# A change to a kernel

A Trainium2 kernel in Tile for eight cores. Each change is traced through the code before it is run; then its result is given, and at the end why.

## The inputs

From the reference program:

~~~python
kernel_name = 'mk_sandwich_d1_jaxref_r4_3895c6'
_drawn_inputs = setup_float32
def setup_float32(seed: int=0):
    np.random.seed(seed)
    _w = jnp.asarray
    def _L0_attn_setup():
        import jax, jax.numpy as jnp
        import numpy as np
        import math
        B, S, D = (4, 512, 256)
        H = 16
        HD = D // H
        DL = 64
        LAMBDA_DECAY = 0.01
        key = jax.random.key(0)
        ks = jax.random.split(key, 8)
        sc = lambda fan_in: 1.0 / math.sqrt(fan_in)
        return {'x': jax.random.normal(ks[0], (B, S, D), dtype=jnp.float32), 'W_q': jax.random.normal(ks[1], (D, D), dtype=jnp.float32) * sc(D), 'W_k': jax.random.normal(ks[2], (D, D), dtype=jnp.float32) * sc(D), 'W_v': jax.random.normal(ks[3], (D, D), dtype=jnp.float32) * sc(D), 'W_o': jax.random.normal(ks[4], (D, D), dtype=jnp.float32) * sc(D), 'W_down_kv': jax.random.normal(ks[5], (D, DL), dtype=jnp.float32) * sc(D), 'W_up_k': jax.random.normal(ks[6], (DL, D), dtype=jnp.float32) * sc(DL), 'W_up_v': jax.random.normal(ks[7], (DL, D), dtype=jnp.float32) * sc(DL)}
    _L0_attn_in = _L0_attn_setup()
    def _L0_ffn_setup():
        import jax, jax.numpy as jnp
        import numpy as np
        HIDDEN = 256
        N_ROUTED = 16
        N_SHARED = 2
        TOP_K = 2
        MID_R = HIDDEN // 4
        MID_S = HIDDEN // 2
        key = jax.random.key(0)
        ks = jax.random.split(key, 8)
        s = 0.02
        return {'x': jax.random.normal(ks[0], (2, 256, HIDDEN), dtype=jnp.float32), 'router_w': jax.random.normal(ks[1], (HIDDEN, N_ROUTED), dtype=jnp.float32) * s, 'wg_r': jax.random.normal(ks[2], (N_ROUTED, HIDDEN, MID_R), dtype=jnp.float32) * s, 'wu_r': jax.random.normal(ks[3], (N_ROUTED, HIDDEN, MID_R), dtype=jnp.float32) * s, 'wd_r': jax.random.normal(ks[4], (N_ROUTED, MID_R, HIDDEN), dtype=jnp.float32) * s, 'wg_s': jax.random.normal(ks[5], (N_SHARED, HIDDEN, MID_S), dtype=jnp.float32) * s, 'wu_s': jax.random.normal(ks[6], (N_SHARED, HIDDEN, MID_S), dtype=jnp.float32) * s, 'wd_s': jax.random.normal(ks[7], (N_SHARED, MID_S, HIDDEN), dtype=jnp.float32) * s}
    _L0_ffn_in = _L0_ffn_setup()
    _d = {'L0_attn_x': _L0_attn_in['x'], 'L0_attn_W_q': _L0_attn_in['W_q'], 'L0_attn_W_k': _L0_attn_in['W_k'], 'L0_attn_W_v': _L0_attn_in['W_v'], 'L0_attn_W_o': _L0_attn_in['W_o'], 'L0_attn_W_down_kv': _L0_attn_in['W_down_kv'], 'L0_attn_W_up_k': _L0_attn_in['W_up_k'], 'L0_attn_W_up_v': _L0_attn_in['W_up_v'], 'L0_ffn_router_w': _L0_ffn_in['router_w'], 'L0_ffn_wg_r': _L0_ffn_in['wg_r'], 'L0_ffn_wu_r': _L0_ffn_in['wu_r'], 'L0_ffn_wd_r': _L0_ffn_in['wd_r'], 'L0_ffn_wg_s': _L0_ffn_in['wg_s'], 'L0_ffn_wu_s': _L0_ffn_in['wu_s'], 'L0_ffn_wd_s': _L0_ffn_in['wd_s']}
    _x0 = _d['L0_attn_x']
    _d['L0_attn_x'] = jax.random.normal(jax.random.fold_in(jax.random.key(0), 1), (2, 2048, 256), dtype=_x0.dtype)
    del _x0
    return _d
def setup_float32(seed=0):
    import zlib
    import numpy as np
    out = dict(_drawn_inputs(seed))
    spreads = {}
    factors = {}
    for name, (base, spread) in spreads.items():
        noise = np.random.default_rng([zlib.crc32(name.encode()), seed]).standard_normal(out[name].shape)
        drawn = base * np.exp(spread * noise) if base else spread * noise
        out[name] = jnp.asarray(drawn.astype(out[name].dtype))
    for name, factor in factors.items():
        out[name] = (out[name] * factor).astype(out[name].dtype)
    return out
def setup_inputs():
    return {k: jnp.asarray(v).astype(jnp.bfloat16) for k, v in setup_float32(0).items()}
~~~

## The kernel

This version passes the check below.

~~~python
import math
from contextlib import ExitStack
import ml_dtypes
import numpy as np
import concourse.bass as bass
from concourse import mybir
F32 = mybir.dt.float32
BF = mybir.dt.bfloat16
U32 = mybir.dt.uint32
ALU = mybir.AluOpType
ACTF = mybir.ActivationFunctionType
AX = mybir.AxisListType
LAM = 0.01
EPS = 1e-5
def input_shard_spec():
    return {"L0_attn_x": ("core_a", None, None)}
def _tables():
    t = np.zeros((4, 128, 12), np.float32)
    lq = math.log(1.0 / 16.0)
    for c in range(4):
        for p in range(128):
            before = p % 32 < 16
            row = [-LAM, lq] if before else [LAM, -LAM * 511 + lq]
            row += [LAM, -LAM * 511] if before else [-LAM, 0.0]
            row += [math.exp(LAM * 511) if before else 0.0, 0.0 if before else math.exp(LAM * 511)]
            for r in (1, 2, 3):
                if c + r < 4:
                    row.append(0.0 if before else math.exp(-LAM * (512 * r - 511)))
                else:
                    row.append(math.exp(-LAM * (512 * (4 - r) - 511)) if before else 0.0)
            t[c, p, : len(row)] = row
    return t
def kernel(tc, ins, outs):
    nc = tc.nc
    np_bf = ml_dtypes.bfloat16
    x = ins["L0_attn_x"]
    out = outs[0]
    tab_d = nc.inline_tensor(_tables(), name="facs")
    ident_d = nc.inline_tensor(np.eye(128).astype(np_bf), name="ident_bf")
    identf_d = nc.inline_tensor(np.eye(128).astype(np.float32), name="ident_f32")
    jj, ii = np.meshgrid(np.arange(128), np.arange(128), indexing="ij")
    dm_d = nc.inline_tensor(np.exp(-2 * LAM * np.maximum(jj - ii, 0)).astype(np.float32), name="dmat")
    sel = np.zeros((16, 8, 128), np.float32)
    for m in range(8):
        sel[2 * m, m, :64] = 1
        sel[2 * m + 1, m, 64:] = 1
    sel_d = nc.inline_tensor(sel.reshape(16, 1024).astype(np_bf), name="selmat")
    with ExitStack() as es:
        wp = es.enter_context(tc.sbuf_pool(name="wp", bufs=1))
        sb = es.enter_context(tc.sbuf_pool(name="sb", bufs=2))
        pp = es.enter_context(tc.sbuf_pool(name="pp", bufs=4))
        pa = es.enter_context(tc.psum_pool(name="pa", bufs=1))
        def W(shape, dt, name):
            return wp.tile(shape, dt, name=name)
        xs = [W([128, 4, 256], BF, f"x{r}") for r in range(4)]
        pid = nc.sync.partition_id()
        def load_x(r):
            nc.sync.dma_start(
                out=xs[r][:],
                in_=x[0, bass.ds(((pid + r) % 4) * 512, 512), :].rearrange("(a p) d -> p a d", p=128),
            )
        wk = W([128, 2, 256], BF, "wk")
        wv = W([128, 2, 256], BF, "wv")
        wq = W([128, 2, 256], BF, "wq")
        wd = W([128, 2, 64], BF, "wd")
        wuk = W([64, 256], BF, "wuk")
        wuv = W([64, 256], BF, "wuv")
        ident = W([128, 128], BF, "ident")
        identf = W([128, 128], F32, "identf")
        tab = W([128, 12], F32, "tab")
        dm = W([128, 1, 128], F32, "dm")
        load_x(0)
        nc.scalar.dma_start(out=wk[:], in_=ins["L0_attn_W_k"][:, :].rearrange("(k p) d -> p k d", p=128))
        nc.scalar.dma_start(out=wv[:], in_=ins["L0_attn_W_v"][:, :].rearrange("(k p) d -> p k d", p=128))
        nc.scalar.dma_start(out=ident[:], in_=ident_d[:, :])
        nc.sync.dma_start(
            out=tab[:], in_=tab_d[bass.ds(pid % 4, 1), :, :].rearrange("a p f -> p (a f)")
        )
        nc.scalar.dma_start(out=wd[:], in_=ins["L0_attn_W_down_kv"][:, :].rearrange("(k p) d -> p k d", p=128))
        nc.scalar.dma_start(out=wq[:], in_=ins["L0_attn_W_q"][:, :].rearrange("(k p) d -> p k d", p=128))
        nc.sync.dma_start(out=wuk[:], in_=ins["L0_attn_W_up_k"][:, :])
        nc.sync.dma_start(out=wuv[:], in_=ins["L0_attn_W_up_v"][:, :])
        load_x(1)
        nc.sync.dma_start(out=dm[:, 0, :], in_=dm_d[:, :])
        load_x(2)
        load_x(3)
        wo = W([128, 2, 256], BF, "wo")
        rw = W([128, 2, 16], BF, "rw")
        wg = W([128, 2, 1280], BF, "wg")
        wu = W([128, 2, 1280], BF, "wu")
        wdn = W([128, 10, 256], BF, "wdn")
        selt = W([16, 1024], BF, "selt")
        nc.sync.dma_start(out=identf[:], in_=identf_d[:, :])
        nc.sync.dma_start(out=wo[:], in_=ins["L0_attn_W_o"][:, :].rearrange("(k p) n -> p k n", p=128))
        nc.sync.dma_start(out=rw[:], in_=ins["L0_ffn_router_w"][:, :].rearrange("(k p) e -> p k e", p=128))
        for dst, r_, s_ in ((wg, "L0_ffn_wg_r", "L0_ffn_wg_s"), (wu, "L0_ffn_wu_r", "L0_ffn_wu_s")):
            for k in range(2):
                nc.sync.dma_start(
                    out=dst[:, k, 0:1024].rearrange("p (e m) -> p e m", m=64),
                    in_=ins[r_][:, k * 128 : (k + 1) * 128, :].rearrange("e p m -> p e m"),
                )
                nc.sync.dma_start(
                    out=dst[:, k, 1024:1280].rearrange("p (e m) -> p e m", m=128),
                    in_=ins[s_][:, k * 128 : (k + 1) * 128, :].rearrange("e p m -> p e m"),
                )
        nc.sync.dma_start(
            out=wdn[:, 0:8, :],
            in_=ins["L0_ffn_wd_r"][:, :, :].rearrange("e m d -> (e m) d").rearrange("(t p) d -> p t d", p=128),
        )
        nc.sync.dma_start(out=wdn[:, 8:10, :], in_=ins["L0_ffn_wd_s"][:, :, :].rearrange("n p d -> p n d"))
        nc.sync.dma_start(out=selt[:], in_=sel_d[:, :])
        es.enter_context(
            tc.manual_schedule(
                engines={
                    mybir.EngineType.PE,
                    mybir.EngineType.Activation,
                    mybir.EngineType.DVE,
                    mybir.EngineType.Pool,
                }
            )
        )
        mhalf = W([128, 4], F32, "mhalf")
        nc.vector.memset(mhalf[:], -0.5)
        warm = W([128, 4], F32, "warm")
        io512 = W([128, 512], F32, "io512")
        nc.gpsimd.iota(io512[:], pattern=[[1, 512]], base=0, channel_multiplier=0, allow_small_or_imprecise_dtypes=True)
        io16 = io512[:, 0:16]
        facq = W([128, 512], F32, "facq")
        fack = W([128, 512], F32, "fack")
        vs = W([128, 16, 16, 32], BF, "vs")
        qs = W([128, 4, 512], BF, "qs")
        kp = W([128, 4, 512], BF, "kp")
        km = W([128, 4, 512], BF, "km")
        ko = W([128, 4, 3, 512], BF, "ko")
        def banks(pool):
            def get(dt=F32):
                return pool.tile([128, 512 if dt == F32 else 1024], dt, name="w", tag="w")[:]
            return get
        def dup(ap):
            p = ap.shape[0]
            n = ap.shape[1] // 16
            return ap.rearrange("p (h d) -> p h d", d=16).unsqueeze(2).to_broadcast([p, n, 2, 16])
        def stats(blocks, name):
            n = len(blocks)
            st = sb.tile([128, n, 6], F32, name=name + "st", tag=f"st{n}", bufs=4)
            mv = sb.tile([128, n, 2], F32, name=name + "mv", tag=f"mv{n}", bufs=8)
            for i in range(n):
                nc.vector.bn_stats(st[:, i, :], blocks[i])
            for i in range(n):
                nc.vector.bn_aggr(mv[:, i, :], st[:, i, :])
            ve = sb.tile([128, n], F32, name=name + "ve", tag=f"ve{n}", bufs=4)
            nc.vector.tensor_scalar(ve[:], mv[:, :, 1], EPS, None, op0=ALU.add)
            rs = sb.tile([128, n], F32, name=name + "rs", tag=f"rs{n}", bufs=8)
            nc.gpsimd.tensor_tensor(rs[:], ve[:], mhalf[:, 0:n], op=ALU.pow)
            return mv, rs
        xns = [W([128, 4, 256], BF, f"xn{r}") for r in range(4)]
        xnT = [W([128, 2, 512], BF, f"xnT{r}") for r in range(4)]
        xst = {}
        def x_stats(r, half):
            xst[r, half] = stats([xs[r][:, 2 * half + i, :] for i in range(2)], "x")
        def x_norm(r, a, eng):
            mv, rs = xst[r, a // 2]
            i = a % 2
            eng.tensor_scalar(
                xns[r][:, a, :], xs[r][:, a, :], mv[:, i, 0:1], rs[:, i : i + 1], op0=ALU.subtract, op1=ALU.mult
            )
        def x_trans(r, half, bk, copy):
            p = bk(BF)
            for k in range(2):
                for i in range(2):
                    a = 2 * half + i
                    nc.tensor.transpose(
                        p[:, k * 256 + i * 128 : k * 256 + i * 128 + 128], xns[r][:, a, k * 128 : (k + 1) * 128], ident[:]
                    )
            copy(
                xnT[r][:, :, half * 256 : half * 256 + 256],
                p[:, 0:512].rearrange("p (k n) -> p k n", k=2),
            )
        wck = W([128, 2, 512], BF, "wck")
        wcv = W([128, 2, 256], BF, "wcv")
        wqd = W([128, 2, 512], BF, "wqd")
        def proj(p, w, r, g, c0, c1):
            for k in range(2):
                nc.tensor.matmul(
                    p[:, 0 : c1 - c0],
                    lhsT=w[:, k, g * 128 : (g + 1) * 128],
                    rhs=xnT[r][:, k, c0:c1],
                    start=k == 0,
                    stop=k == 1,
                )
        def k_out(dst, p, c0, c1, col):
            nc.vector.scalar_tensor_tensor(
                dst, p, tab[:, col : col + 1], fack[:, c0:c1], op0=ALU.mult, op1=ALU.mult
            )
        def prep_k0(g, bk):
            p = bk()
            proj(p, wck, 0, g, 0, 512)
            k_out(kp[:, g, 0:128], p[:, 0:128], 0, 128, 4)
            k_out(km[:, g, 128:512], p[:, 128:512], 128, 512, 5)
        def prep_k0_rest(g, bk):
            p = bk()
            proj(p, wck, 0, g, 128, 512)
            k_out(kp[:, g, 128:512], p[:, 0:384], 128, 512, 4)
        def prep_k(r, g, bk):
            p = bk()
            proj(p, wck, r, g, 0, 512)
            k_out(ko[:, g, r - 1, :], p, 0, 512, 5 + r)
        def prep_q(g, c0, c1, bk):
            p = bk()
            proj(p, wqd, 0, g, c0, c1)
            nc.vector.tensor_tensor(qs[:, g, c0:c1], p[:, 0 : c1 - c0], facq[:, c0:c1], op=ALU.mult)
        def prep_v(r, a2, bk, copy):
            p = bk()
            for a in (2 * a2, 2 * a2 + 1):
                for k in range(2):
                    nc.tensor.matmul(
                        p[:, (a % 2) * 256 : (a % 2) * 256 + 256],
                        lhsT=xnT[r][:, k, a * 128 : (a + 1) * 128],
                        rhs=wcv[:, k, :],
                        start=k == 0,
                        stop=k == 1,
                    )
            copy(
                vs[:, 4 * r + 2 * a2 : 4 * r + 2 * a2 + 2, :, 0:16],
                p.rearrange("p (a h d) -> p a h d", a=2, d=16),
            )
        order = []
        for a in range(4):
            if a < 3:
                order += [(a, g, r, h) for r in range(4) for g in range(4) for h in range(4)]
            else:
                order += [(a, g, r, h) for g in range(4) for r in range(4) for h in range(4)]
        tiles = []
        while order:
            n = 3 - len(tiles) % 2
            tiles.append(order[:n])
            order = order[n:]
        accs = {}
        def qk(ps, t, ti):
            n = 3 - ti % 2
            s = ps.tile([128, n, 512], F32, name="s", tag=f"s{n}")
            pt = pp.tile([128, n, 512], BF, name="p", tag=f"p{n}")
            for kk in range(4):
                for i, (a, g, r, h) in enumerate(t):
                    rows = slice(32 * h, 32 * h + 32)
                    cols = slice(kk * 128, kk * 128 + 128)
                    if r == 0:
                        kt = (kp if kk <= a else km)[rows, g, cols]
                    else:
                        kt = ko[rows, g, r - 1, cols]
                    nc.tensor.matmul(
                        s[:, i, cols], lhsT=kt, rhs=qs[rows, g, a * 128 : (a + 1) * 128], start=True, stop=True
                    )
            own = [i for i, (a, g, r, h) in enumerate(t) if r == 0]
            while own:
                n = sum(1 for i in own if t[i][0] == t[own[0]][0])
                a, i = t[own[0]][0], own[0]
                v = s[:, i : i + n, a * 128 : (a + 1) * 128]
                nc.vector.tensor_tensor(v, v, dm[:].to_broadcast([128, n, 128]), op=ALU.mult)
                own = own[n:]
            nc.scalar.activation(pt[:, 0 : len(t), :], s[:, 0 : len(t), :], ACTF.Exp)
            return pt
        def pv(t, pt):
            done = []
            for kk in range(4):
                for i, (a, g, r, h) in t:
                    if a not in accs:
                        accs[a] = pa.tile([128, 512], F32, name="acc", tag="acc")
                    nc.tensor.matmul(
                        accs[a][32 * h : 32 * h + 32, g * 128 : (g + 1) * 128],
                        lhsT=vs[:, 4 * r + kk, 4 * g + h, :],
                        rhs=pt[:, i, kk * 128 : (kk + 1) * 128],
                        start=(g, r, kk) == (0, 0, 0),
                        stop=(r, kk) == (3, 3),
                        skip_group_check=True,
                    )
            for _, (a, g, r, h) in t:
                if (r, h) == (3, 3):
                    if a == 3:
                        done.append((a, [g]))
                    elif g == 3:
                        done.append((a, [0, 1, 2, 3]))
            return done
        osb = {}
        def norm(a, gs, bk):
            if a not in osb:
                osb[a] = W([128, 256], BF, f"o_{a}")
            g0, n = gs[0], len(gs)
            u = sb.tile([128, 512], F32, name="u", tag="u")
            nc.vector.tensor_copy(u[:, 0 : n * 128], accs[a][:, g0 * 128 : (g0 + n) * 128])
            yield
            p = bk()
            for i in range(n):
                nc.tensor.transpose(p[:, i * 128 : (i + 1) * 128], u[:, i * 128 : (i + 1) * 128], identf[:])
            v = p[:, 0 : n * 128].rearrange("p (h d) -> p h d", d=32)
            rc = sb.tile([128, 16], F32, name="rc", tag="rc")
            nc.vector.reciprocal(rc[:, 0 : 4 * n], v[:, :, 16])
            nc.vector.tensor_tensor(
                osb[a][:, g0 * 64 : (g0 + n) * 64].rearrange("p (h d) -> p h d", d=16),
                v[:, :, 0:16],
                rc[:, 0 : 4 * n].unsqueeze(2).to_broadcast([128, 4 * n, 16]),
                op=ALU.mult,
            )
            yield
        def post(a, bk, tail):
            def T(shape, dt, name):
                return W(shape, dt, f"{name}_{a}")
            p = bk(BF)
            for k in range(2):
                nc.tensor.transpose(p[:, k * 128 : (k + 1) * 128], osb[a][:, k * 128 : (k + 1) * 128], ident[:])
            oT = T([128, 2, 128], BF, "oT")
            nc.vector.tensor_copy(oT[:].rearrange("p k n -> p (k n)"), p[:, 0:256])
            yield
            y = bk()[:, 0:256]
            for k in range(2):
                nc.tensor.matmul(y, lhsT=oT[:, k, :], rhs=wo[:, k, :], start=k == 0, stop=k == 1)
            mv1, rs1 = stats([y], "y")
            yield
            x1s = T([128, 256], F32, "x1s")
            nc.vector.scalar_tensor_tensor(x1s[:], y, rs1[:, 0:1], xs[0][:, a, :], op0=ALU.mult, op1=ALU.add)
            mv, rs = stats([x1s[:]], "z")
            yield
            x2 = T([128, 256], BF, "x2")
            nc.vector.tensor_scalar(x2[:], x1s[:], mv[:, 0, 0:1], rs[:, 0:1], op0=ALU.subtract, op1=ALU.mult)
            nb = T([128, 1], F32, "nb")
            nc.vector.tensor_tensor(nb[:], mv1[:, 0, 0:1], rs1[:, 0:1], op=ALU.mult)
            yield
            p = bk(BF)
            for k in range(2):
                nc.tensor.transpose(p[:, k * 128 : (k + 1) * 128], x2[:, k * 128 : (k + 1) * 128], ident[:])
            x2T = T([128, 2, 128], BF, "x2T")
            nc.vector.tensor_copy(x2T[:].rearrange("p k n -> p (k n)"), p[:, 0:256])
            yield
            def mid(w, m, cnt):
                p = bk()
                for i in range(cnt):
                    for k in range(2):
                        nc.tensor.matmul(
                            p[:, i * 128 : (i + 1) * 128],
                            lhsT=w[:, k, (m + i) * 128 : (m + i + 1) * 128],
                            rhs=x2T[:, k, :],
                            start=k == 0,
                            stop=k == 1,
                        )
                return p[:, 0 : cnt * 128]
            def gate(m, cnt):
                gp = mid(wg, m, cnt)
                w = cnt * 128
                th = sb.tile([128, 512], F32, name="th", tag="th")
                nc.scalar.activation(th[:, 0:w], gp, ACTF.Tanh, scale=0.5)
                t1 = sb.tile([128, 512], BF, name="t1", tag="t1")
                nc.vector.scalar_tensor_tensor(t1[:, 0:w], th[:, 0:w], 1.0, gp, op0=ALU.add, op1=ALU.mult)
                return t1[:, 0:w]
            hT = T([128, 10, 128], BF, "hT")
            lp = bk()[:, 0:16]
            for k in range(2):
                nc.tensor.matmul(lp, lhsT=x2T[:, k, :], rhs=rw[:, k, :], start=k == 0, stop=k == 1)
            mx = T([128, 1], F32, "mx")
            nc.vector.reduce_max(mx[:], lp, axis=AX.X)
            e = T([128, 16], F32, "e")
            nc.vector.tensor_scalar(e[:], lp, mx[:, 0:1], None, op0=ALU.subtract)
            nc.scalar.activation(e[:], e[:], ACTF.Exp)
            t1 = gate(8, 2)
            yield
            up = mid(wu, 8, 2)
            nc.vector.scalar_tensor_tensor(
                hT[:, 8:10, :].rearrange("p a n -> p (a n)"), t1, 0.5, up, op0=ALU.mult, op1=ALU.mult
            )
            top = T([128, 8], F32, "top")
            idx = T([128, 8], U32, "idx")
            sm = T([128, 1], F32, "sm")
            den = T([128, 1], F32, "den")
            idf = T([128, 2], F32, "idf")
            wt = T([128, 2], F32, "wt")
            nc.vector.max_with_indices(top[:], idx[:], e[:])
            nc.vector.reduce_sum(sm[:], e[:], axis=AX.X)
            nc.vector.reduce_sum(den[:], top[:, 0:2], axis=AX.X)
            nc.vector.tensor_copy(idf[:], idx[:, 0:2])
            if not tail:
                yield
            nc.vector.scalar_tensor_tensor(den[:], sm[:], 1e-9, den[:], op0=ALU.mult, op1=ALU.add)
            nc.vector.reciprocal(den[:], den[:])
            nc.vector.tensor_scalar(wt[:], top[:, 0:2], den[:, 0:1], 0.5, op0=ALU.mult, op1=ALU.mult)
            cb = T([128, 2, 16], BF, "cb")
            for j in range(2):
                nc.vector.tensor_scalar(
                    cb[:, j, :], io16, idf[:, j : j + 1], wt[:, j : j + 1], op0=ALU.is_equal, op1=ALU.mult
                )
            comb = T([128, 16], BF, "comb")
            nc.vector.tensor_tensor(comb[:], cb[:, 0, :], cb[:, 1, :], op=ALU.add)
            combT = T([16, 128], BF, "combT")
            yield
            for m in (0, 4):
                t1 = gate(m, 4)
                if m == 0:
                    p = bk(BF)
                    nc.tensor.transpose(p[0:16, 0:128], comb[:], ident[:])
                    nc.vector.tensor_copy(combT[:], p[0:16, 0:128])
                yield
                up = mid(wu, m, 4)
                t2 = sb.tile([128, 512], BF, name="t2", tag="t2")
                nc.vector.tensor_tensor(t2[:], t1, up, op=ALU.mult)
                yield
                cp = bk()
                for i in range(4):
                    nc.tensor.matmul(
                        cp[:, i * 128 : (i + 1) * 128],
                        lhsT=selt[:, (m + i) * 128 : (m + i + 1) * 128],
                        rhs=combT[:, :],
                        start=True,
                        stop=True,
                    )
                nc.vector.tensor_tensor(hT[:, m : m + 4, :].rearrange("p a n -> p (a n)"), t2[:], cp, op=ALU.mult)
                yield
            y = bk()[:, 0:256]
            for j, m in enumerate((8, 9, 0, 1, 2, 3, 4, 5, 6, 7)):
                nc.tensor.matmul(y, lhsT=hT[:, m, :], rhs=wdn[:, m, :], start=j == 0, stop=j == 9)
                if j == 5:
                    yield
            mv2, rs2 = stats([y], "y")
            yield
            t0 = T([128, 256], F32, "t0")
            nc.vector.scalar_tensor_tensor(t0[:], y, rs2[:, 0:1], x1s[:], op0=ALU.mult, op1=ALU.add)
            nc.vector.scalar_tensor_tensor(nb[:], mv2[:, 0, 0:1], rs2[:, 0:1], nb[:], op0=ALU.mult, op1=ALU.add)
            fin = T([128, 256], BF, "fin")
            nc.vector.tensor_scalar(fin[:], t0[:], nb[:, 0:1], None, op0=ALU.subtract)
            every = T([128, 8, 256], BF, "every")
            with tc.collective(replica_groups=[list(range(8))], shared_outs=[every[:]], sems=1) as cc:
                (recv,) = cc.sems
                cc.remote_dma_broadcast_einops(every[:], fin[:], remote_sem=recv, repeat="R p f -> S p R f")
                cc.wait_inc(recv, 16, acquire=[every[:]])
            o = out[:, :, :].rearrange("z s d -> (z s) d").rearrange("(r a p) d -> p r a d", r=8, p=128)
            nc.sync.dma_start(out=o[:, :, a, :], in_=every[:])
            yield
        V, S, G = nc.vector, nc.scalar, nc.gpsimd
        with tc.psum_pool(name="pw", bufs=7) as pw:
            bk = banks(pw)
            S.activation(warm[:], mhalf[:], ACTF.Exp)
            pj = bk()
            def warmup(n):
                for _ in range(n):
                    nc.tensor.matmul(
                        pj[:, 0:256], lhsT=wk[:, 0, 0:128], rhs=wv[:, 0, :], start=True, stop=True, skip_group_check=True
                    )
            wkvT = W([128, 2, 256], BF, "wkvT")
            p = bk()
            for dt_ in range(2):
                for k in range(2):
                    o = p[:, dt_ * 256 + k * 128 : dt_ * 256 + (k + 1) * 128]
                    nc.tensor.matmul(o, lhsT=wk[:, k, dt_ * 128 : (dt_ + 1) * 128], rhs=ident[:], start=True, stop=False)
                    nc.tensor.matmul(o, lhsT=wv[:, k, dt_ * 128 : (dt_ + 1) * 128], rhs=ident[:], start=False, stop=True)
            S.copy(wkvT[:].rearrange("p a b -> p (a b)"), p)
            S.activation(fack[:], io512[:], ACTF.Exp, bias=tab[:, 3:4], scale=tab[:, 2:3])
            x_stats(0, 0)
            x_stats(0, 1)
            wcT = W([64, 256], BF, "wcT")
            warmup(2)
            p = bk()
            for dt_ in range(2):
                nc.tensor.matmul(p[0:64, 0:256], lhsT=wd[:, dt_, :], rhs=wkvT[:, dt_, :], start=dt_ == 0, stop=dt_ == 1)
            S.copy(wcT[:], p[0:64, 0:256])
            S.activation(facq[:], io512[:], ACTF.Exp, bias=tab[:, 1:2], scale=tab[:, 0:1])
            warmup(2)
            pw0, pw1, pwv = bk(), bk(), bk()
            nc.tensor.matmul(pw0, lhsT=wcT[:, 0:128], rhs=dup(wuk[:]), start=True, stop=True)
            nc.tensor.matmul(pw1, lhsT=wcT[:, 128:256], rhs=dup(wuk[:]), start=True, stop=True)
            S.copy(wck[:, 0, :], pw0)
            for a in range(4):
                x_norm(0, a, V)
            x_trans(0, 0, bk, S.copy)
            S.copy(wck[:, 1, :], pw1)
            x_trans(0, 1, bk, V.tensor_copy)
            for k in range(2):
                nc.tensor.matmul(
                    pwv[:, k * 256 : (k + 1) * 256], lhsT=wcT[:, k * 128 : (k + 1) * 128], rhs=wuv[:], start=True, stop=True
                )
            S.copy(
                wqd[:].rearrange("p k n -> p (k n)").rearrange("p (h t d) -> p h t d", t=2, d=16),
                dup(wq[:].rearrange("p k n -> p (k n)")),
            )
            G.memset(vs[:, 0:4, :, 16:32], 1.0)
            x_stats(1, 0)
            x_stats(1, 1)
            prep_k0(0, bk)
            p = bk()
            for g in range(4):
                proj(p[:, g * 128 : (g + 1) * 128], wqd, 0, g, 0, 128)
            V.tensor_tensor(
                qs[:, :, 0:128],
                p.rearrange("p (g n) -> p g n", g=4),
                facq[:, 0:128].unsqueeze(1).to_broadcast([128, 4, 128]),
                op=ALU.mult,
            )
            S.copy(wcv[:].rearrange("p k n -> p (k n)"), pwv)
        for a in range(4):
            x_norm(1, a, G)
        G.memset(vs[:, 4:8, :, 16:32], 1.0)
        bg = []
        def at(pos, f, *args):
            bg.append((pos, lambda: f(*args)))
        with tc.psum_pool(name="ps", bufs=1, reuse_waits="tile") as ps:
            def bk(dt=F32):
                return ps.tile([128, 512 if dt == F32 else 1024], dt, name="m", tag="m", bufs=2)[:]
            at(0, prep_k0, 1, bk)
            at(1, prep_k0, 2, bk)
            at(1, prep_v, 0, 0, bk, S.copy)
            at(2, prep_v, 0, 1, bk, S.copy)
            at(2.5, prep_k0, 3, bk)
            for r in (1, 2, 3):
                b = 6.4 * r
                if r < 3:
                    def ahead(r=r):
                        x_stats(r + 1, 0)
                        x_stats(r + 1, 1)
                        for a in range(4):
                            x_norm(r + 1, a, G)
                        G.memset(vs[:, 4 * (r + 1) : 4 * (r + 2), :, 16:32], 1.0)
                    at(b - 5, ahead)
                at(b - 5, x_trans, r, 0, bk, V.tensor_copy)
                at(b - 4.2, x_trans, r, 1, bk, V.tensor_copy)
                at(b - 3.2, prep_k, r, 0, bk)
                at(b - 2, prep_k, r, 1, bk)
                at(b - 1, prep_v, r, 0, bk, V.tensor_copy)
                at(b, prep_v, r, 1, bk, V.tensor_copy)
                at(b + 0.8, prep_k, r, 2, bk)
                at(b + 2.4, prep_k, r, 3, bk)
            for g in range(4):
                at(21.5 + g, prep_q, g, 128, 512, bk)
                at(22 + g, prep_k0_rest, g, bk)
            bg.sort(key=lambda e: e[0])
            gens = []
            pend = []
            def chain(*gs):
                for g_ in gs:
                    yield from g_
            def drain():
                t, pt = pend.pop(0)
                for piece in sorted({b[0] for b in t}):
                    for a, gs in pv([(i, b) for i, b in enumerate(t) if b[0] == piece], pt):
                        nrm = norm(a, gs, bk)
                        next(nrm)
                        gens.append(chain(nrm, post(a, bk, False)) if a < 3 else nrm)
            for ti, t in enumerate(tiles):
                pend.append((t, qk(ps, t, ti)))
                while bg and bg[0][0] <= ti:
                    bg.pop(0)[1]()
                if gens and next(gens[0], 1) == 1:
                    gens.pop(0)
                    if gens:
                        next(gens[0])
                if len(pend) > 2:
                    drain()
            while pend:
                drain()
            for gen in gens:
                for _ in gen:
                    pass
        with tc.psum_pool(name="pt", bufs=7, reuse_waits="tile") as ptail:
            for _ in post(3, banks(ptail), True):
                pass
~~~

## The check

Each version is built for the chip and then run in the instruction-level simulator with its race detector on. The run must end, and the outputs must be finite and agree with the reference within bounds. A version can fail by a data race, a semaphore race, a deadlock, NaN or inf, wrong values, a read of memory that it has not written, or a refusal by the build. The simulator fills memory that was never written with NaN and refuses most reads of bytes that still belong to an earlier tile. Tile gives a tile its slot at its first write; tiles of one tag take their slots in the order in which the code first writes them, while other ready work may be reordered; a deadlock over slots is found when the kernel is built. The race detector takes semaphore waits and drains, with what follows from them, as order. Queue order serves between TensorE's matmuls and transposes, except in the row-tile case below; on another engine it does not order a compute instruction's write after an earlier compute instruction's read, whatever the distance. It also counts as data races, when nothing orders them, two engines on one PSUM bank and 32-partition quadrant, reads included; two matmuls from different row tiles of one tiling mode into one bank and quadrant; and two Pool instructions in which different Q7 cores both read or both write the same 16 partitions, the cores being counted from each operand's start partition. A wait on an engine's compute instruction covers its earlier compute instructions. Most reads of SBUF or PSUM bytes last written under another tensor's name are refused, padding included.

## Change 1, to the kernel above

~~~diff
--- before.py
+++ after.py
@@ -49,7 +49,6 @@
         wp = es.enter_context(tc.sbuf_pool(name="wp", bufs=1))
         sb = es.enter_context(tc.sbuf_pool(name="sb", bufs=2))
         pp = es.enter_context(tc.sbuf_pool(name="pp", bufs=4))
-        pa = es.enter_context(tc.psum_pool(name="pa", bufs=1))
         def W(shape, dt, name):
             return wp.tile(shape, dt, name=name)
         xs = [W([128, 4, 256], BF, f"x{r}") for r in range(4)]
@@ -121,6 +120,8 @@
         )
         mhalf = W([128, 4], F32, "mhalf")
         nc.vector.memset(mhalf[:], -0.5)
+        zero = W([128, 128], BF, "zero")
+        nc.vector.memset(zero[:], 0.0)
         warm = W([128, 4], F32, "warm")
         io512 = W([128, 512], F32, "io512")
         nc.gpsimd.iota(io512[:], pattern=[[1, 512]], base=0, channel_multiplier=0, allow_small_or_imprecise_dtypes=True)
@@ -195,20 +196,27 @@
         def prep_k0(g, bk):
             p = bk()
             proj(p, wck, 0, g, 0, 512)
-            k_out(kp[:, g, 0:128], p[:, 0:128], 0, 128, 4)
+            k_out(kp[:, g, 0:256], p[:, 0:256], 0, 256, 4)
             k_out(km[:, g, 128:512], p[:, 128:512], 128, 512, 5)
         def prep_k0_rest(g, bk):
             p = bk()
-            proj(p, wck, 0, g, 128, 512)
-            k_out(kp[:, g, 128:512], p[:, 0:384], 128, 512, 4)
+            proj(p, wck, 0, g, 256, 512)
+            k_out(kp[:, g, 256:512], p[:, 0:256], 256, 512, 4)
         def prep_k(r, g, bk):
             p = bk()
             proj(p, wck, r, g, 0, 512)
             k_out(ko[:, g, r - 1, :], p, 0, 512, 5 + r)
-        def prep_q(g, c0, c1, bk):
-            p = bk()
-            proj(p, wqd, 0, g, c0, c1)
-            nc.vector.tensor_tensor(qs[:, g, c0:c1], p[:, 0 : c1 - c0], facq[:, c0:c1], op=ALU.mult)
+        def prep_q(g0, half, bk):
+            p = bk()
+            c = slice(half * 256, half * 256 + 256)
+            for g in range(2):
+                proj(p[:, g * 256 : (g + 1) * 256], wqd, 0, g0 + g, c.start, c.stop)
+            nc.vector.tensor_tensor(
+                qs[:, g0 : g0 + 2, c],
+                p.rearrange("p (g n) -> p g n", g=2),
+                facq[:, c].unsqueeze(1).to_broadcast([128, 2, 256]),
+                op=ALU.mult,
+            )
         def prep_v(r, a2, bk, copy):
             p = bk()
             for a in (2 * a2, 2 * a2 + 1):
@@ -224,15 +232,14 @@
                 vs[:, 4 * r + 2 * a2 : 4 * r + 2 * a2 + 2, :, 0:16],
                 p.rearrange("p (a h d) -> p a h d", a=2, d=16),
             )
-        order = []
-        for a in range(4):
-            if a < 3:
-                order += [(a, g, r, h) for r in range(4) for g in range(4) for h in range(4)]
-            else:
-                order += [(a, g, r, h) for g in range(4) for r in range(4) for h in range(4)]
+        order = [(a, g, r, h) for r in range(4) for g in range(4) for a in range(2) for h in range(4)]
+        first = len(order)
+        order += [(a, g, r, h) for a in (2, 3) for g in range(4) for r in range(4) for h in range(4)]
         tiles = []
         while order:
             n = 3 - len(tiles) % 2
+            if sum(map(len, tiles)) < first:
+                n = min(n, first - sum(map(len, tiles)))
             tiles.append(order[:n])
             order = order[n:]
         accs = {}
@@ -260,12 +267,12 @@
                 own = own[n:]
             nc.scalar.activation(pt[:, 0 : len(t), :], s[:, 0 : len(t), :], ACTF.Exp)
             return pt
-        def pv(t, pt):
+        def pv(t, pt, pa):
             done = []
             for kk in range(4):
                 for i, (a, g, r, h) in t:
                     if a not in accs:
-                        accs[a] = pa.tile([128, 512], F32, name="acc", tag="acc")
+                        accs[a] = pa.tile([128, 512], F32, name="acc", tag=f"acc{a % 2 if a < 2 else 0}")
                     nc.tensor.matmul(
                         accs[a][32 * h : 32 * h + 32, g * 128 : (g + 1) * 128],
                         lhsT=vs[:, 4 * r + kk, 4 * g + h, :],
@@ -274,6 +281,9 @@
                         stop=(r, kk) == (3, 3),
                         skip_group_check=True,
                     )
+            nc.tensor.matmul(
+                accs[a][:, 0:256], lhsT=zero[:], rhs=wv[:, 0, :], start=False, stop=False, skip_group_check=True
+            )
             for _, (a, g, r, h) in t:
                 if (r, h) == (3, 3):
                     if a == 3:
@@ -482,15 +492,7 @@
             x_stats(1, 0)
             x_stats(1, 1)
             prep_k0(0, bk)
-            p = bk()
-            for g in range(4):
-                proj(p[:, g * 128 : (g + 1) * 128], wqd, 0, g, 0, 128)
-            V.tensor_tensor(
-                qs[:, :, 0:128],
-                p.rearrange("p (g n) -> p g n", g=4),
-                facq[:, 0:128].unsqueeze(1).to_broadcast([128, 4, 128]),
-                op=ALU.mult,
-            )
+            prep_q(0, 0, bk)
             S.copy(wcv[:].rearrange("p k n -> p (k n)"), pwv)
         for a in range(4):
             x_norm(1, a, G)
@@ -498,16 +500,39 @@
         bg = []
         def at(pos, f, *args):
             bg.append((pos, lambda: f(*args)))
-        with tc.psum_pool(name="ps", bufs=1, reuse_waits="tile") as ps:
-            def bk(dt=F32):
-                return ps.tile([128, 512 if dt == F32 else 1024], dt, name="m", tag="m", bufs=2)[:]
-            at(0, prep_k0, 1, bk)
-            at(1, prep_k0, 2, bk)
-            at(1, prep_v, 0, 0, bk, S.copy)
-            at(2, prep_v, 0, 1, bk, S.copy)
-            at(2.5, prep_k0, 3, bk)
+        def chain(*gs):
+            for g_ in gs:
+                yield from g_
+        def one(pool, tag):
+            def get(dt=F32):
+                return pool.tile([128, 512 if dt == F32 else 1024], dt, name=tag, tag=tag)[:]
+            return get
+        gens = []
+        pend = []
+        def drain(pool):
+            t, pt = pend.pop(0)
+            for piece in sorted({b[0] for b in t}):
+                for a, gs in pv([(i, b) for i, b in enumerate(t) if b[0] == piece], pt, pool):
+                    bk = one(pool, f"m{a % 2}") if a > 1 else lambda *dt, a=a: late[a](*dt)
+                    nrm = norm(a, gs, bk)
+                    next(nrm)
+                    gens.append(chain(nrm, post(a, bk, False)) if a < 3 else nrm)
+        def step(i):
+            if len(gens) > i and next(gens[i], 1) == 1:
+                gens.pop(i)
+        late = {}
+        ps = es.enter_context(tc.psum_pool(name="ps", bufs=1, reuse_waits="tile"))
+        ntiles = sum(1 for t in tiles if t[0][0] < 2)
+        with tc.psum_pool(name="pa", bufs=1, reuse_waits="tile") as pa:
+            bk = one(pa, "m")
+            at(0, prep_v, 0, 0, bk, S.copy)
+            at(1, prep_v, 0, 1, bk, S.copy)
+            at(1.5, prep_k0, 1, bk)
+            at(2, prep_q, 2, 0, bk)
+            at(3, prep_k0, 2, bk)
+            at(5, prep_k0, 3, bk)
             for r in (1, 2, 3):
-                b = 6.4 * r
+                b = 12.8 * r
                 if r < 3:
                     def ahead(r=r):
                         x_stats(r + 1, 0)
@@ -515,43 +540,46 @@
                         for a in range(4):
                             x_norm(r + 1, a, G)
                         G.memset(vs[:, 4 * (r + 1) : 4 * (r + 2), :, 16:32], 1.0)
-                    at(b - 5, ahead)
-                at(b - 5, x_trans, r, 0, bk, V.tensor_copy)
-                at(b - 4.2, x_trans, r, 1, bk, V.tensor_copy)
-                at(b - 3.2, prep_k, r, 0, bk)
-                at(b - 2, prep_k, r, 1, bk)
-                at(b - 1, prep_v, r, 0, bk, V.tensor_copy)
-                at(b, prep_v, r, 1, bk, V.tensor_copy)
-                at(b + 0.8, prep_k, r, 2, bk)
-                at(b + 2.4, prep_k, r, 3, bk)
+                    at(b - 6, ahead)
+                at(b - 8, x_trans, r, 0, bk, V.tensor_copy)
+                at(b - 6.8, x_trans, r, 1, bk, V.tensor_copy)
+                at(b - 5, prep_k, r, 0, bk)
+                at(b - 3, prep_k, r, 1, bk)
+                at(b - 1.8, prep_v, r, 0, bk, V.tensor_copy)
+                at(b - 0.8, prep_v, r, 1, bk, V.tensor_copy)
+                at(b + 2, prep_k, r, 2, bk)
+                at(b + 4, prep_k, r, 3, bk)
             for g in range(4):
-                at(21.5 + g, prep_q, g, 128, 512, bk)
-                at(22 + g, prep_k0_rest, g, bk)
+                at(33 + 4 * g, prep_k0_rest, g, bk)
+            for g in range(2):
+                at(35 + 4 * g, prep_q, 2 * g, 1, bk)
             bg.sort(key=lambda e: e[0])
-            gens = []
-            pend = []
-            def chain(*gs):
-                for g_ in gs:
-                    yield from g_
-            def drain():
-                t, pt = pend.pop(0)
-                for piece in sorted({b[0] for b in t}):
-                    for a, gs in pv([(i, b) for i, b in enumerate(t) if b[0] == piece], pt):
-                        nrm = norm(a, gs, bk)
-                        next(nrm)
-                        gens.append(chain(nrm, post(a, bk, False)) if a < 3 else nrm)
-            for ti, t in enumerate(tiles):
+            for ti, t in enumerate(tiles[:ntiles]):
                 pend.append((t, qk(ps, t, ti)))
                 while bg and bg[0][0] <= ti:
                     bg.pop(0)[1]()
-                if gens and next(gens[0], 1) == 1:
-                    gens.pop(0)
-                    if gens:
-                        next(gens[0])
                 if len(pend) > 2:
-                    drain()
+                    drain(pa)
+            assert not bg
+            ti = ntiles
+            while pend and pend[0][0][0][0] < 2:
+                if ti < ntiles + 2:
+                    pend.append((tiles[ti], qk(ps, tiles[ti], ti)))
+                    ti += 1
+                drain(pa)
+        with tc.psum_pool(name="pb", bufs=1, reuse_waits="tile") as pb:
+            late[0], late[1] = one(pb, "m0"), one(pb, "m1")
+            while ti < len(tiles):
+                t = tiles[ti]
+                pend.append((t, qk(ps, t, ti)))
+                step(0)
+                if ti % 2:
+                    step(1)
+                if len(pend) > 2:
+                    drain(pb)
+                ti += 1
             while pend:
-                drain()
+                drain(pb)
             for gen in gens:
                 for _ in gen:
                     pass
~~~

### Trace

1. The diff, hunk by hunk.
   - The one-bank `pa` pool leaves `es`.
   - `zero` [128,128] bf16 is added, with a DVE memset.
   - `prep_k0` widens `kp` to columns 0:256. `prep_k0_rest` now covers 256:512. `prep_q` handles two groups by 256 columns.
   - `order` puts r, g, a in {0,1}, h first, then a = 2, 3. The tile split is clamped at `first`.
   - `pv` takes a pool, uses tags `acc0`/`acc1`, and ends with a matmul of `zero` into columns 0:256.
   - The opening Q projection becomes `prep_q(0, 0, bk)`.
   - `ps` moves from a `with` to `es.enter_context`. Pools `pa` and `pb` are nested after it, with tags `m`, `m0`, `m1`.
   - `bg` positions change, `late` supplies banks for a = 0, 1, and `step` replaces the old generator advance.
   - The tail block with pool `pt` is not in the diff, so it stays.

2. Split. `first` = 4·4·2·4 = 128. Pairs of tiles take 5 blocks, so tiles 0..49 hold 125 and tile 50 (n = 3) holds exactly the last 3. `ntiles` = 51. Tile 51 is odd and has n = 2, matching `n = 3 - ti % 2` in `qk`. The clamp never changes a width.

3. Are K and Q ready for every `qk`? Work in `bg` at position p runs after the `qk` of the first ti >= p.
   - Group 1 starts at block 8, tile 3: `prep_k0(1)` at 1.5 runs after tile 2.
   - Group 2 starts at block 16, tile 6: `prep_q(2,0)` runs after tile 2 and `prep_k0(2)` after tile 3.
   - Group 3, block 24, tile 9: `prep_k0(3)` runs after tile 5.
   - r = 1, b = 12.8: `ko` group 0 is written after tile 8 and first read in tile 12. Group 1 is written after 10 and read in 16, group 2 after 15 and read in 19, group 3 after 17 and read in 22.
   - r = 3, b = 38.4: writes come after 34, 36, 41, 43, against reads at 38, 41, 44, 48.
   All of these are in time.

4. Columns. For a <= 1 the choice `kp if kk <= a else km` reads `kp` only below 256 and `km` from 128 up, both written by `prep_k0`. For a = 2, 3 the rest comes from `prep_k0_rest` at 33, 37, 41, 45 and `prep_q(…,1)` at 35 and 39, before tile 51. In `prep_k0_rest` the projection is 256 wide and `p[:, 0:256]` is read. `assert not bg` holds, since the last position is 45.

5. V and the norms. `prep_v(0, …)` runs after tiles 0 and 1, and the first drain is at ti = 2. `x_norm(2)` is issued at 6.8 and `x_trans(2,0)` at 17.6; r = 3 has 19.6 against 30.4. `vs` ones are set by the same `ahead`. Closed.

6. Does the `zero` matmul corrupt the sums? Tile 0 holds h = 0, 1, 2 of a = 0. Each quadrant's `start` clears that quadrant's bits over the bank. The zero product then overwrites columns 128:256 with 0 and sets their bits, and group 1 later adds onto 0. Columns 256:512 stay clear until their first write. Values in started quadrants are right, and `wv` is finite.

7. What does it do in quadrants not yet started? After tile 0, quadrant 3 of `accs[0]` has had no `start`. The matmul has `start=False`, so it adds where an older tile left the bit set. Tile 51 repeats this for quadrants 2 and 3 of `accs[2]`. The later `start` on that quadrant overwrites columns 0:128 and clears the bits of 128:256, so no result keeps it. Whether an accumulation onto an earlier tile's bytes counts as a refused read is not shown by the printed lines. This stays open as a possible G.

8. Collisions. The zero matmul and the `pv` matmuls all contract over 128 partitions, so no different row tiles meet in the bank. DVE copies from `accs[3]` between its groups are ordered by Tile's dependencies.

9. Hand-over. After the loop tiles 49 and 50 are pending. The `while` issues `qk` 51, drains 49, issues `qk` 52, drains 50, and leaves with ti = 53. `next(nrm)` only copies `u`. `bk` is called later, when `late[0]` and `late[1]` exist. Two `u` slots hold a = 0 and 1, and both are transposed early in `pb`.

10. Single-buffer tags `m0`, `m1`. In `post`, each bank's readers are written before the next `bk` call: `lp` before `gate`, `gp` inside `gate`, `y` before `t0`. Generator 0 ends near tile 72, before generator 2 starts near 78. Generator 1 ends near 81, before a = 3 first needs `m1` near 85. For tag `t1`, the two generators meet at tile 65 with one tile held each, which fits two slots. No cycle is found.

11. PSUM banks, 8 per partition, 2 KiB each. While `pw` is open: 7. Then `ps`: `s2` is [128,2,512] F32 = 2 banks and `s3` = 3, making 5. `pa`: `m`, `acc0`, `acc1` = 3, total 8. `pb`: `m0`, `m1`, `acc0` = 3, total 8.

12. What is open at the tail? Before the change `ps` closed with its own `with`, leaving `pa` (1) and `pt` (7), exactly 8. Now `ps = es.enter_context(tc.psum_pool(name="ps", bufs=1, reuse_waits="tile"))` closes only with `es`, and the tail sits inside `with ExitStack() as es:`. The unchanged line is `tc.psum_pool(name="pt", bufs=7, reuse_waits="tile")`, each slot [128,512] F32 or 1024 bf16, one bank. The sum is 5 + 7 = 12 banks = 24 KiB against 16 KiB. The Trainium skill's PSUM page gives 8 banks of 2 KiB per partition.

13. Could seven slots not be needed? `post(3, …)` calls `bk` well over seven times under tag `w`, and the pool asks for `bufs=7` regardless. Nothing in the printed lines closes `ps` earlier, so only 3 banks are left for 7 slots.

14. Weighing. The bank total at the tail is over on every schedule and is met while the kernel is built, before any simulated instruction. The accumulation into unstarted quadrants (step 7) could only matter in simulation. The forecast is that the build will refuse the kernel for lack of PSUM space when `pt` is placed beside the still-open `ps`.

Verdict before the run: the build refuses it (chance of passing: 5 in 100).

### Result

The version was refused by the build.

~~~text
ValueError: Not enough space for pool "pt" with 14 kb per partition, max_allocated=0 in MemoryType.PSUM. There was 3 banks left
Pool allocated at kernel.py:669
~~~

## Trying a fix

Step 12 already found this fault. The 14 kb per partition asked for by `pt` are seven 2 KiB banks, and the 3 banks left are the eight less the 5 that `s2` and `s3` of `ps` hold. The line at fault ties `ps` to `es`; this repair frees it between `pb` and `pt`.

~~~diff
--- before.py
+++ after.py
@@ -522,5 +522,6 @@
                 gens.pop(i)
         late = {}
-        ps = es.enter_context(tc.psum_pool(name="ps", bufs=1, reuse_waits="tile"))
+        scores = es.enter_context(ExitStack())
+        ps = scores.enter_context(tc.psum_pool(name="ps", bufs=1, reuse_waits="tile"))
         ntiles = sum(1 for t in tiles if t[0][0] < 2)
         with tc.psum_pool(name="pa", bufs=1, reuse_waits="tile") as pa:
@@ -584,4 +585,5 @@
                 for _ in gen:
                     pass
+        scores.close()
         with tc.psum_pool(name="pt", bufs=7, reuse_waits="tile") as ptail:
             for _ in post(3, banks(ptail), True):
~~~

Closing the nested stack after `pb` leaves all 8 banks free, and `pt` takes 7. During `pa` and `pb` the total stays 5 + 3 = 8, and the pools still close innermost first. The refusal may have hidden a second fault: after tile 0 the `zero` matmul accumulates into quadrant 3 of `accs[0]` before its `start`, possibly onto bytes of an earlier tile. That risk keeps the chance moderate. Chance of passing: 62 in 100.

The patched version read memory that it had not written, or went out of bounds.

~~~text
concourse.bass_interp.WorkerFailure: Worker process crashed during simulation: 1 (exit code 1), 2 (exit code 1), 3 (exit code 1), 4 (exit code 1), 5 (exit code 1), 6 (exit code 1), 7 (exit code 1), 8 (exit code 1)
Worker 1 raised RuntimeError: Attempt to read data for psum tensor acc_365 (id: 18) accessed memory that's potentially conflicting with
- w_273 (line 138, id: 9)
(The other workers' errors are in this exception's `raised`, and on stderr.)
~~~

### A second try, on top of the first

The PSUM refusal is gone; step 7's open case, hidden by it, now shows. The message says that `acc_365` accessed memory conflicting with `w_273`. The tag `w` belongs to `pw`, closed before `pa` opens. Tile 0 drains heads 0, 1, 2 of a = 0, so only three quadrants of `accs[0]` have had a `start`. The added `zero` matmul then covers all 128 partitions with `start=False`; where the bits of quadrant 3 are still set it accumulates, which likely is the refused read. Tile 1 leaves quadrants 1 to 3 of `accs[1]` the same way, tile 51 two of `accs[2]`. This repair puts columns 0:256 of every quadrant under the accumulator's own name first. Seeding at the tile's creation covers all four accumulators and keeps each per-tile `zero` matmul.

~~~diff
--- before.py
+++ after.py
@@ -274,4 +274,7 @@
                     if a not in accs:
                         accs[a] = pa.tile([128, 512], F32, name="acc", tag=f"acc{a % 2 if a < 2 else 0}")
+                        nc.tensor.matmul(
+                            accs[a][:, 0:256], lhsT=zero[:], rhs=wv[:, 0, :], start=True, stop=False, skip_group_check=True
+                        )
                     nc.tensor.matmul(
                         accs[a][32 * h : 32 * h + 32, g * 128 : (g + 1) * 128],
~~~

The seed clears the bank's bits in all four quadrants and overwrites columns 0:256 with 0, so every later `zero` matmul meets only the accumulator's own bytes. Each head's `start` still overwrites its block, group 1 adds onto 0, and columns 256:512 keep clear bits until groups 2 and 3. Four matmuls are added and no space. The risk is an untested later part: `pb`, its slots, or the tail. Chance of passing: 83 in 100.

The patched version passed the check.

The run confirms that both patches together pass the check. The first try ran `scores.close()` without the seed: it got past the build and met the refused read. No run had the seed without `scores.close()`, and the patched version was not run on a chip. Closing `scores` returns five banks before `pt`, and the seed gives each accumulator's columns 0:256 its own zeros, so the accumulation onto older bytes is gone. Both faults are cured, not quieted. The change is kept whole, with four matmuls added; no other place needs mending.

## Why change 1 failed

A pool must fit beside every pool still open, within the 8 banks of 2 KiB per partition that the Trainium skill's PSUM page gives. Before the change the `with` of `ps` ended ahead of the tail, and only the one-bank `pa` stayed open beside `pt`.

The second fault has its own rule. A matmul with `start=False` adds wherever the written-bit is set, so it reads those bytes, and the check refuses such a read of bytes last written under another tensor's name. The bits belong to the physical bank and outlive a pool.

Before the change each accumulating matmul wrote only its own head's quadrant, after a `start` there had cleared the bits. By step 7's account the stale sums reach no result, so this second fault lies in the read, not in a wrong value.

On a chip. The build refuses this version, so no program exists and nothing reaches a chip.

The trace in hindsight. Step 12 decided it, and step 13 closed the escape that the seven slots might not be asked for. Step 7 left the accumulating `zero` matmul open. The first try got past the build, and its run then refused such a read; with the seed in place the patched version passed. Step 14 was right to put the bank total first, since the build stops before any simulated instruction. The patched version keeps the readiness, slot and hand-over arrangements of steps 3 to 10, and its pass bears them out as a whole, though no run tested them one by one.

To carry over. When a PSUM pool moves from its own `with` to an outer `ExitStack`, add up the banks of every pool still open at each later pool, including unchanged code after the edited region, against 8 per partition. When a matmul with `start=False` covers quadrants that have had no `start`, ask whose bytes it adds onto.
